# Taylor-feature causal attention followed by a deep windowed-attention feed-forward stack

A Trainium2 kernel in Tile, and a series of changes to it. Each change is traced through the code, then its result is given.

The first loop, `slot(k)`, runs causal attention with a second-order feature map for every batch and group of four heads: PE forms scores and weighted sums, ScalarE squares and forms the inverse roots of the norms, and `attn_out` and `to_state` leave the result in the SBUF tiles `state[b]` (for the last batch, in the first steps of the second loop). The second loop walks `units`, one per layer, batch and block of 128 tokens, as a software pipeline in which `at(t, lag, step)` runs each stage of a unit at a fixed number of steps after its projection. PSUM is shared through the tags `mm` and `tr` with two slots each and `s` with one, and several SBUF tags have a single slot. PE instructions keep the order in which the code writes them; other engines are ordered by tile accesses, slot releases and the edges that `issue_behind` adds.

## The kernel

This version passes the check below.

~~~python
from contextlib import ExitStack
import concourse.bass as bass
import concourse.tile as tile
from concourse import mybir
from concourse._compat import with_exitstack
from concourse.masks import make_identity
F32 = mybir.dt.float32
BF16 = mybir.dt.bfloat16
AF = mybir.ActivationFunctionType
ALU = mybir.AluOpType
AX = mybir.AxisListType
PSUM = bass.MemoryType.PSUM
P = 128
DM = 128
H = 16
FD = 16
HD = 64
W = 32
NEG = -(2.0**100)
EPS = 1e-5
FILL = 16
IN_STEP = 55
@with_exitstack
def sandwich_kernel(ctx: ExitStack, tc: tile.TileContext, ins: dict, out: bass.AP):
    nc = tc.nc
    x_d = ins["L0_attn_hidden_states"]
    B, N, _ = x_d.shape
    NB = N // P
    assert B >= 2
    DEPTH = ins["L0_ffn_Wqkv"].shape[0]
    INNER = H * HD
    DI = ins["L0_ffn_W2"].shape[1]
    CH = [(c, min(P, DI - c)) for c in range(0, DI, P)]
    NCH = len(CH)
    const = ctx.enter_context(tc.tile_pool(name="const", bufs=1))
    ident = const.tile([P, P], F32, tag="ident", name="ident")
    make_identity(nc, ident)
    identb = const.tile([P, P], BF16, tag="identb", name="identb")
    nc.vector.tensor_copy(identb, ident)
    eps = const.tile([P, 1], F32, tag="eps", name="eps")
    nc.vector.memset(eps, EPS)
    dram = ctx.enter_context(tc.tile_pool(name="dram", bufs=1, space=bass.MemoryType.DRAM))
    x1 = [dram.tile([P, NB, DM], F32, tag=f"x1_{b}", name=f"x1_{b}") for b in range(B)]
    state = [const.tile([P, N + 1], F32, tag=f"state_{b}", name=f"state_{b}") for b in range(B)]
    for b in range(B):
        nc.vector.memset(state[b][HD:P, 0:1], 0.0)
    NV = 3 * DEPTH + 2 * NCH * DEPTH
    vec = const.tile([P, NV + 1], F32, tag="vec", name="vec")
    g_c, b_c, b2_c = (vec[:, i * DEPTH : (i + 1) * DEPTH] for i in range(3))
    b1_c = vec[:, 3 * DEPTH : NV].rearrange("p (c l) -> p c l", l=DEPTH)
    gw = vec[:, NV : NV + 1]
    mask = const.tile([P, 2 * W], BF16, tag="mask", name="mask")
    mask0 = const.tile([P, 2 * W], BF16, tag="mask0", name="mask0")
    each = const.tile([2 * W, P], BF16, tag="each", name="each")
    for a in range(2):
        for w in range(4):
            nc.vector.tensor_copy(
                each[W * a : W * (a + 1), W * w : W * (w + 1)], ident[W * a : W * (a + 1), W * a : W * (a + 1)]
            )
    def transposed(ps, src, rows, cols):
        nc.tensor.transpose(ps[:cols, :rows], src, ident[:rows, :rows])
    tables, exps, divisions, copies = [], [], [], []
    def log_and_exp(behind):
        ld = nc.scalar.preload_act_table_set("natural_log_exp_and_others")
        if behind is not None:
            issue_behind(ld, behind)
        tables.append(ld)
    def gelu_only():
        ld = nc.scalar.preload_act_table_set("gelu_and_others")
        issue_behind(ld, exps[-1])
        tables.append(ld)
    def issue_behind(later, earlier):
        tc.add_manual_dep(
            later.ins, earlier.ins.name,
            mybir.DependencyInfo(mybir.DependencyClass.NoSync, mybir.DependencyReason.DATA),
            reason="order on an engine",
        )
    def inverse_root(dst, src, bias=0.0):
        ln = nc.scalar.activation(dst, src, AF.Ln, bias=bias)
        issue_behind(ln, tables[-1])
        exps.append(nc.scalar.activation(dst, dst, AF.Exp, scale=-0.5))
    def layer_norm(pool, dst, src, nb, by_log=False):
        st = pool.tile([P, nb, 6], F32, tag="ln_st", name="ln_st")
        mv = pool.tile([P, nb, 2], F32, tag="ln_mv", name="ln_mv")
        rs = pool.tile([P, nb], F32, tag="ln_rs", name="ln_rs")
        for j in range(nb):
            nc.vector.bn_stats(st[:, j, :], src[:, j, :])
        for j in range(nb):
            nc.vector.bn_aggr(mv[:, j, :], st[:, j, :])
        if by_log:
            inverse_root(rs, mv[:, :, 1], eps)
        else:
            nc.vector.tensor_scalar(rs, mv[:, :, 1], EPS, None, ALU.add)
            nc.scalar.activation(rs, rs, AF.Sqrt)
            nc.vector.reciprocal(rs, rs)
        for j in range(nb):
            nc.vector.tensor_scalar(
                dst[:, j, :], src[:, j, :], mv[:, j, 0:1], rs[:, j : j + 1], ALU.subtract, ALU.mult
            )
    psum = ctx.enter_context(tc.tile_pool(name="psum", bufs=2, space=PSUM))
    wl = ctx.enter_context(tc.tile_pool(name="wl", bufs=2))
    f2 = ctx.enter_context(tc.tile_pool(name="f2", bufs=2))
    f3 = ctx.enter_context(tc.tile_pool(name="f3", bufs=3))
    f1 = ctx.enter_context(tc.tile_pool(name="f1", bufs=1))
    HF = HD // 2
    NP = H // 2
    NQ = H // 4
    xin = {}
    def load_x(b):
        t = f2.tile([P, NP, W + P], F32, tag="kT", name=f"xin_{b}")
        xin[b] = t.rearrange("p a b -> p (a b)")[:, : NB * DM].rearrange("p (n d) -> p n d", d=DM)
        nc.sync.dma_start(xin[b], x_d[b].rearrange("(n p) d -> p n d", p=P))
    tw = wl.tile([P, 3, 2, 512], F32, tag="wqkv", name="tw")
    a_w = ins["attn_w"].rearrange("p (t s c) -> p t s c", t=3, s=2)
    nc.sync.dma_start(tw[:, 0], a_w[:, 0])
    load_x(0)
    nc.sync.dma_start(tw[:, 1], a_w[:, 1])
    nc.sync.dma_start(tw[:, 2], a_w[:, 2])
    nc.sync.dma_start(vec, ins["vectors"])
    wqk = tw[:, 0]
    wvT = tw[:, 1].rearrange("p s c -> p (s c)")
    woT = tw[:, 2].rearrange("p s (c d) -> p (s c) d", d=DM)
    keep = const.tile([P, P], F32, tag="keep", name="keep")
    nc.gpsimd.memset(keep, 1.0)
    nc.gpsimd.affine_select(
        out=keep, in_=keep, compare_op=ALU.is_ge, fill=0.0, base=0, pattern=[[1, P]], channel_multiplier=-1,
    )
    same = const.tile([P, P], F32, tag="same", name="same")
    nc.vector.memset(same, 0.0)
    for a in range(2):
        nc.vector.memset(same[HD * a : HD * (a + 1), HD * a : HD * (a + 1)], 1.0)
    eps4 = const.tile([P, 1], F32, tag="eps4", name="eps4")
    nc.vector.memset(eps4, 4.0 * EPS)
    t = f3.tile([P, 2, 512], F32, tag="v0", name="tri")
    tri = t.rearrange("p a b -> p (a b)")[:, : 2 * P].rearrange("p (a b) -> p a b", b=P)
    nc.gpsimd.memset(tri, 0.0)
    nc.gpsimd.affine_select(
        out=tri[:, 0, :], in_=tri[:, 0, :], compare_op=ALU.is_ge, fill=NEG,
        base=0, pattern=[[1, P]], channel_multiplier=-1,
    )
    nc.gpsimd.affine_select(
        out=tri[:, 1, :], in_=tri[:, 1, :], compare_op=ALU.is_ge, fill=NEG,
        base=0, pattern=[[-1, P]], channel_multiplier=1,
    )
    for qd in range(4):
        r = slice(qd * W, (qd + 1) * W)
        nc.vector.tensor_copy(mask[r].rearrange("p (s j) -> p s j", s=2), tri[r, :, r])
    nc.vector.tensor_copy(mask0, mask)
    nc.vector.memset(mask0[0:W, 0:W], NEG)
    NG = NQ * B
    bt = [dict() for _ in range(B)]
    gr = [dict() for _ in range(NG)]
    def norm_in(b):
        if b + 1 < B:
            load_x(b + 1)
        bt[b]["xl"] = xl = f1.tile([P, NB, DM], F32, tag="xn", name=f"xl_{b}")
        layer_norm(f2, xl, xin.pop(b), NB, by_log=True)
    def in_by_features(b):
        xl = bt[b].pop("xl")
        ps = psum.tile([P, NB, P], F32, tag="tr", name="tr")
        for j in range(NB):
            transposed(ps[:, j, :], xl[:, j, :], P, P)
        bt[b]["xlT"] = xlT = f2.tile([P, N], F32, tag="ge", name=f"xlT_{b}")
        nc.scalar.copy(xlT, ps.rearrange("p a b -> p (a b)"))
        cb = f2.tile([P, NB], F32, tag="cb", name=f"cb_{b}")
        nc.vector.memset(cb[:, 0:1], 0.0)
        nc.vector.tensor_reduce(cb[:, 1:NB], ps[:, : NB - 1, :], AX.X, ALU.add)
        for j in range(2, NB):
            nc.vector.tensor_tensor(cb[:, j : j + 1], cb[:, j : j + 1], cb[:, j - 1 : j], ALU.add)
        bt[b]["cb"] = cb
    def sums_before(b):
        ps = psum.tile([P, NP, NB], F32, tag="tr", name="vs")
        for c in range(NP):
            nc.tensor.matmul(ps[:, c, :], wvT[:, c * P : (c + 1) * P], bt[b]["cb"], start=True, stop=True)
        bt[b]["vs"] = vs = f2.tile([P, NP, NB], F32, tag="vs", name=f"vs_{b}")
        nc.vector.tensor_copy(vs, ps)
    def project_qk(G):
        b, g = divmod(G, NQ)
        gr[G]["qk"] = qk = f2.tile([P, 2, N], F32, tag="pe", name=f"tqk_{G}")
        for s in range(2):
            ps = psum.tile([P, N], F32, tag="tr", name="qk")
            nc.tensor.matmul(ps, wqk[:, s, g * P : (g + 1) * P], bt[b]["xlT"], start=True, stop=True)
            nc.scalar.copy(qk[:, s], ps)
    def project_v(G):
        b, g = divmod(G, NQ)
        gr[G]["v"] = v = f3.tile([P, NB, 4 * HD], F32, tag="v0", name=f"tv_{G}")
        for j0 in range(0, NB, 2):
            ps = psum.tile([P, 2, 4 * HD], F32, tag="tr", name="vv")
            for j in range(2):
                nc.tensor.matmul(
                    ps[:, j], bt[b]["xlT"][:, (j0 + j) * P : (j0 + j + 1) * P],
                    wvT[:, g * 4 * HD : (g + 1) * 4 * HD], start=True, stop=True,
                )
            nc.vector.tensor_copy(v[:, j0 : j0 + 2], ps)
    STEPS = [[0], [1], [2, 3]]
    steps = [(G, s) for G in range(NG) for s in range(len(STEPS))]
    def squares(k):
        G, s = steps[k]
        qk = gr[G]["qk"]
        sc = [psum.tile([P, 2, N], F32, tag="mm", name="sc") for _ in range(2)]
        at_, places = 0, []
        for m in STEPS[s]:
            n = N - m * P
            for h in range(4):
                r = slice(32 * h, 32 * h + 32)
                nc.tensor.matmul(
                    sc[h // 2][:, h % 2, at_ : at_ + n],
                    qk[r, 1, m * P : (m + 1) * P], qk[r, 0, m * P :], start=True, stop=True,
                    skip_group_check=True,
                )
            places.append((m, at_, n))
            at_ += n
        am = f2.tile([P, 4, 512], F32, tag=("qk", "v2")[k % 2], name="am")
        for i in range(2):
            nc.scalar.activation(
                am[:, 2 * i : 2 * i + 2, :at_], sc[i][:, :, :at_], AF.Square, bias=1.0, scale=0.25
            )
        for m, o, n in places:
            nc.vector.scalar_tensor_tensor(
                am[:, :, o : o + P], am[:, :, o : o + P], 1.0,
                keep.unsqueeze(1).to_broadcast([P, 4, P]), ALU.add, ALU.mult,
            )
        gr[G]["am", s] = am, places
    def weigh(k):
        G, s = steps[k]
        b, g = divmod(G, NQ)
        if s == 0:
            gr[G]["y"] = psum.tile([P, 2, N], F32, tag="s", name="y", bufs=1)
        y, v = gr[G]["y"], gr[G]["v"]
        am, places = gr[G].pop(("am", s))
        for m, o, n in places:
            for h in range(4):
                r = slice(HD * (h % 2), HD * (h % 2 + 1))
                nc.tensor.matmul(
                    y[r, h // 2, m * P :], v[:, m, h * HD : (h + 1) * HD], am[:, h, o : o + n],
                    start=(m == 0), stop=(m == NB - 1), skip_group_check=True,
                )
        if s == len(STEPS) - 1:
            yT = f2.tile([P, 2, NB, P], F32, tag="sq", name="yT")
            with tc.high_priority():
                for i in range(2):
                    nc.vector.tensor_tensor(
                        yT[:, i], y[:, i].rearrange("p (n m) -> p n m", m=P),
                        bt[b]["vs"][:, 2 * g + i, :].unsqueeze(2).to_broadcast([P, NB, P]), ALU.add,
                    )
            ysq = f2.tile([P, 2, N], F32, tag="t1", name="ysq")
            nc.scalar.activation(ysq, yT.rearrange("p a n m -> p a (n m)"), AF.Square)
            gr[G]["yT"], gr[G]["ysq"] = yT, ysq
    def head_norm(G):
        yT, ysq = gr[G].pop("yT"), gr[G].pop("ysq")
        rs = f2.tile([P, 2, N], F32, tag="t2", name="rs")
        for i in range(2):
            ps = psum.tile([P, N], F32, tag="tr", name="ms")
            nc.tensor.matmul(ps, same, ysq[:, i], start=True, stop=True)
            ln = nc.scalar.activation(rs[:, i], ps, AF.Ln, bias=eps4, scale=1.0 / HD)
            issue_behind(ln, tables[-1])
        exps.append(nc.scalar.activation(rs, rs, AF.Exp, scale=-0.5))
        gr[G]["yn"] = yn = f1.tile([P, 2, N], F32, tag=("qT", "pT", "on", "oT")[G % NQ], name="yn")
        nc.vector.scalar_tensor_tensor(
            yn.rearrange("p a n -> p (a n)"), yT.rearrange("p a n m -> p (a n m)"), gw,
            rs.rearrange("p a n -> p (a n)"), ALU.mult, ALU.mult,
        )
    def attn_out(b):
        po = psum.tile([P, NB, DM], F32, tag="tr", name="po")
        for nb in range(NB):
            for c in range(NP):
                nc.tensor.matmul(
                    po[:, nb, :], gr[NQ * b + c // 2]["yn"][:, c % 2, nb * P : (nb + 1) * P], woT[:, c, :],
                    start=(c == 0), stop=(c == NP - 1),
                )
        xr = f1.tile([P, NB, DM], F32, tag="xr", name="xr")
        nc.sync.dma_start(xr, x_d[b].rearrange("(n p) d -> p n d", p=P))
        t = f1.tile([P, NCH, N], F32, tag="gT", name="ao")
        ao = t[:, 0].rearrange("p (n d) -> p n d", d=DM)
        layer_norm(f2, ao, po, NB, by_log=True)
        nc.gpsimd.tensor_tensor(xr, xr, ao, ALU.add)
        nc.sync.dma_start(x1[b], xr)
        t = f1.tile([P, N], F32, tag="xnT", name="xs")
        bt[b]["xs"] = xs = t.rearrange("p (n d) -> p n d", d=DM)
        layer_norm(f2, xs, xr, NB, by_log=True)
    def to_state(b):
        xs = bt[b].pop("xs")
        ps = psum.tile([P, NB, P], F32, tag="tr", name="tr")
        for j in range(NB):
            transposed(ps[:, j, :], xs[:, j, :], P, P)
        pf = ps.rearrange("p a b -> p (a b)")
        for a in range(2):
            r = slice(HD * a, HD * (a + 1))
            nc.vector.tensor_copy(state[b][r, a : N + a], pf[r])
    def slot(k):
        G, ph = divmod(k, len(STEPS))
        b, g = divmod(G, NQ)
        if k < len(steps):
            squares(k)
        if ph == 0 and 0 <= G - 2 < NG:
            head_norm(G - 2)
        if ph == 1 and G + 1 < NG:
            project_qk(G + 1)
        if ph == 2 and G + 1 < NG:
            project_v(G + 1)
        if g == 0 and ph == 1 and b + 1 < B:
            norm_in(b + 1)
        if g == 1 and ph == 0 and b + 1 < B:
            in_by_features(b + 1)
        if g == 1 and ph == 1 and b + 1 < B:
            sums_before(b + 1)
        if g == 1 and ph == 2 and b >= 1 and k < len(steps):
            attn_out(b - 1)
        if g == 2 and ph == 2 and b >= 1 and k < len(steps):
            to_state(b - 1)
        if 0 <= k - 2 < len(steps):
            weigh(k - 2)
    rot = const.tile([P, 4, NB, HD], F32, tag="rot", name="rot")
    nc.sync.dma_start(rot, ins["rotary"].rearrange("k (n p) d -> p k n d", p=P))
    qks = const.tile([P, 2, DEPTH, HD], F32, tag="qks", name="qks")
    for s, nm in enumerate(("q_scale", "k_scale")):
        nc.sync.dma_start(
            qks[:, s].rearrange("p l d -> p (l d)"),
            ins[f"L0_ffn_{nm}"].rearrange("l d -> (l d)").partition_broadcast(P),
        )
    def load_layer(l):
        wqkv = wl.tile([P, 3, 2, 512], F32, tag="wqkv", name=f"wqkv_{l}")
        nc.sync.dma_start(
            wqkv, ins["L0_ffn_Wqkv"][l].rearrange("p (t s c) -> p t s c", t=3, s=2)
        )
        wo = wl.tile([P, NP, DM], F32, tag="wo", name=f"wo_{l}")
        nc.sync.dma_start(wo, ins["L0_ffn_Wo"][l].rearrange("(c p) d -> p c d", p=P))
        w1 = wl.tile([P, 2 * DI], F32, tag="w1", name=f"w1_{l}")
        nc.sync.dma_start(w1, ins["L0_ffn_W1"][l])
        w2 = wl.tile([P, NCH, DM], F32, tag="w2", name=f"w2_{l}")
        for c, (c0, cn) in enumerate(CH):
            nc.sync.dma_start(w2[:cn, c, :], ins["L0_ffn_W2"][l, c0 : c0 + cn, :])
        tab = wl.tile([P, 4, NB, HD], F32, tag="tab", name=f"tab_{l}")
        for s in range(2):
            sc = qks[:, s, l, :]
            nc.gpsimd.tensor_tensor(
                tab[:, 2 * s], rot[:, 2 * s], sc.unsqueeze(1).to_broadcast([P, NB, HD]), ALU.mult
            )
            for a, o in ((0, HF), (HF, 0)):
                nc.gpsimd.tensor_tensor(
                    tab[:, 2 * s + 1, :, a : a + HF],
                    rot[:, 2 * s + 1, :, a : a + HF],
                    sc[:, o : o + HF].unsqueeze(1).to_broadcast([P, NB, HF]),
                    ALU.mult,
                )
        return dict(wqkv=wqkv, wo=wo, w1=w1, w2=w2, tab=tab)
    def proj(u, s):
        L, b, j = u["L"], u["b"], u["j"]
        wqkv, tab = L["wqkv"], L["tab"]
        lhs = state[b][:, j * P : (j + 1) * P]
        if s == 0:
            u["ss"] = f2.tile([P, 2, H], F32, tag="ss", name="ss")
            u["qk"] = f2.tile([P, 2, H, 2, HF], F32, tag="qk", name="qk")
        ss, qk = u["ss"], u["qk"]
        ps = psum.tile([P, 2, H, HF], F32, tag="mm", name="mm")
        for a in range(2):
            nc.tensor.matmul(
                ps[:, a].rearrange("p h d -> p (h d)"), lhs, wqkv[:, s, a, :], start=True, stop=True
            )
        sq = f2.tile([P, H, 2, HF], F32, tag="sq", name="sq")
        t1 = f2.tile([P, 2, H, HF], F32, tag="t1", name="t1")
        t2 = f2.tile([P, 2, H, HF], F32, tag="t2", name="t2")
        def turned(a):
            nc.vector.tensor_tensor(
                t2[:, a], ps[:, 1 - a],
                tab[:, 2 * s + 1, j, HF * a : HF * (a + 1)].unsqueeze(1).to_broadcast([P, H, HF]),
                ALU.mult,
            )
        def straight():
            nc.vector.tensor_tensor(
                t1, ps,
                tab[:, 2 * s, j, :].rearrange("p (a d) -> p a d", a=2).unsqueeze(2)
                .to_broadcast([P, 2, H, HF]),
                ALU.mult,
            )
        def squared(a):
            nc.scalar.activation(sq[:, :, a, :], ps[:, a], AF.Square)
        turned(0)
        turned(1)
        straight()
        squared(0)
        squared(1)
        u["sq", s] = sq
        nc.gpsimd.tensor_tensor(qk[:, s].rearrange("p h a d -> p a h d"), t1, t2, ALU.add)
    def sum_squares(u, s):
        su = nc.vector.tensor_reduce(
            u["ss"][:, s], u["sq", s].rearrange("p h a d -> p h (a d)"), AX.X, ALU.add
        )
        if divisions:
            issue_behind(su, divisions[-1])
    def unit_length(u):
        ss, qk = u["ss"], u["qk"]
        inverse_root(ss, ss)
        nc.gpsimd.tensor_scalar(ss, ss, 1e12, None, ALU.min)
        for i in range(2):
            t = qk[:, i].rearrange("p h a d -> p h (a d)")
            nc.gpsimd.tensor_tensor(
                t, t, ss[:, i, :].unsqueeze(2).to_broadcast([P, H, HD]), ALU.mult
            )
    def values(u):
        L, b, j = u["L"], u["b"], u["j"]
        lhs = state[b][:, j * P : (j + 1) * P]
        v0 = f3.tile([P, 2, 512], F32, tag="v0", name="v0")
        ps = psum.tile([P, 2, 512], F32, tag="mm", name="mm")
        for p in range(2):
            nc.tensor.matmul(ps[:, p, :], lhs, L["wqkv"][:, 2, p, :], start=True, stop=True)
        u["v0"], u["v0ps"] = v0, ps
    def spread(u):
        j, v0 = u["j"], u["v0"]
        cp = nc.scalar.copy(v0, u.pop("v0ps"))
        if copies:
            issue_behind(cp, copies[-1])
        v2 = f2.tile([P, 4, 512], F32, tag="v2", name="v2")
        for p in range(2):
            if j == 0:
                nc.gpsimd.memset(v2[HD * p : HD * p + W, 0, :], 0.0)
            else:
                nc.sync.dma_start(v2[HD * p : HD * p + W, 0, :], u["B"]["v0"][P - W : P, p, :])
            nc.sync.dma_start(v2[HD * p + W : HD * (p + 1), 0, :], v0[0:W, p, :])
            for w in range(1, 4):
                nc.sync.dma_start(
                    v2[HD * p : HD * (p + 1), w, :], v0[W * (w - 1) : W * (w + 1), p, :]
                )
        u["B"]["v0"] = v0
        u["v2"] = v2
    def by_features(u, c):
        j, qk, B_ = u["j"], u["qk"], u["B"]
        if c == 0:
            u["qT"] = f1.tile([P, NP, P], F32, tag="qT", name="qT")
            if j == 0:
                B_["kT"] = f2.tile([P, NP, W + P], F32, tag="kT", name="kT")
                nc.gpsimd.memset(B_["kT"][:, :, :W], 0.0)
            u["kT"] = B_["kT"]
        for s in range(2):
            ps = psum.tile([P, 4, P], F32, tag="tr", name="tr")
            for i in range(4):
                h0 = 2 * (c + i)
                transposed(ps[:, i, :], qk[:, s, h0 : h0 + 2].rearrange("p h a d -> p (h a d)"), P, P)
            dst = u["qT"][:, c : c + 4, :] if s == 0 else u["kT"][:, c : c + 4, W:]
            with tc.high_priority():
                copies.append(nc.scalar.copy(dst, ps))
        if c == NP - 4 and j < NB - 1:
            B_["kT"] = f2.tile([P, NP, W + P], F32, tag="kT", name="kT")
            nc.gpsimd.tensor_copy(B_["kT"][:, :, :W], u["kT"][:, :, P:])
    def scores(u):
        qT, kT = u["qT"], u["kT"]
        sp = psum.tile([P, 2, NP, 2 * W], F32, tag="s", name="sp", bufs=1)
        for p in range(2):
            r = slice(W * p, W * (p + 1))
            lhs, mk = (identb, mask0) if u["j"] == 0 else (each[r], mask[r])
            nc.tensor.matmul(
                sp[:, p], lhs, mk.unsqueeze(1).to_broadcast([lhs.shape[0], NP, 2 * W]),
                start=True, stop=False, skip_group_check=True,
            )
        for pair in range(NP):
            for w in range(4):
                for p in range(2):
                    nc.tensor.matmul(
                        sp[W * w : W * (w + 1), p, pair, :],
                        qT[HD * p : HD * (p + 1), pair, W * w : W * (w + 1)],
                        kT[HD * p : HD * (p + 1), pair, W * w : W * (w + 2)],
                        start=False, stop=True, skip_group_check=True,
                    )
        mx = f2.tile([P, 2, NP], F32, tag="mx", name="mx")
        with tc.high_priority():
            nc.vector.tensor_reduce(mx, sp, AX.X, ALU.max, negate=True)
        pe = f2.tile([P, NP, 2, 2 * W], F32, tag="pe", name="pe")
        for pair in range(NP):
            for p in range(2):
                ex = nc.scalar.activation(
                    pe[:, pair, p, :], sp[:, p, pair, :], AF.Exp, bias=mx[:, p, pair : pair + 1]
                )
                issue_behind(ex, tables[-1])
        exps.append(ex)
        su = f2.tile([P, NP, 2], F32, tag="su", name="su")
        nc.vector.tensor_reduce(su, pe, AX.X, ALU.add)
        nc.vector.reciprocal(su, su)
        u["pe"], u["su"] = pe, su
    def by_keys(u):
        pe = u["pe"]
        u["pT"] = pT = f1.tile([P, NP, P], F32, tag="pT", name="pT")
        for c in range(0, NP, 4):
            ps = psum.tile([P, 4, P], F32, tag="tr", name="tr")
            for i in range(4):
                transposed(ps[:, i, :], pe[:, c + i].rearrange("p a k -> p (a k)"), P, P)
            with tc.high_priority():
                nc.scalar.copy(pT[:, c : c + 4, :], ps)
    def weigh_values(u):
        v2, pT, su = u["v2"], u["pT"], u["su"]
        po = psum.tile([P, 2, NP, HD], F32, tag="s", name="po", bufs=1)
        for pair in range(NP):
            for w in range(4):
                for p in range(2):
                    r = slice(HD * p, HD * (p + 1))
                    nc.tensor.matmul(
                        po[W * w : W * (w + 1), p, pair, :],
                        pT[r, pair, W * w : W * (w + 1)],
                        v2[r, w, HD * pair : HD * (pair + 1)],
                        start=True, stop=True,
                    )
        u["on"] = on = f1.tile([P, NP, 2, HD], F32, tag="on", name="on")
        with tc.high_priority():
            dv = nc.vector.tensor_tensor(
                on.rearrange("t c p d -> t p c d"), po,
                su.rearrange("t c p -> t p c").unsqueeze(3).to_broadcast([P, 2, NP, HD]), ALU.mult,
            )
        divisions.append(dv)
    def out_by_features(u):
        on = u["on"]
        u["oT"] = oT = f1.tile([P, NP, P], F32, tag="oT", name="oT")
        for c in range(0, NP, 4):
            ps = psum.tile([P, 4, P], F32, tag="tr", name="tr")
            for i in range(4):
                transposed(ps[:, i, :], on[:, c + i].rearrange("p a d -> p (a d)"), P, P)
            with tc.high_priority():
                nc.scalar.copy(oT[:, c : c + 4, :], ps)
    def out_project(u):
        L, b, j, oT = u["L"], u["b"], u["j"], u["oT"]
        py = psum.tile([P, P], F32, tag="tr", name="py")
        for c in range(NP):
            nc.tensor.matmul(py, L["wo"][:, c, :], oT[:, c, :], start=(c == 0), stop=(c == NP - 1))
        for a in range(2):
            r = slice(HD * a, HD * (a + 1))
            sl = state[b][r, j * P + a : (j + 1) * P + a]
            with tc.high_priority():
                nc.vector.tensor_tensor(sl, py[r], sl, ALU.add)
    def feed_norm(u):
        b = u["b"]
        ps = psum.tile([P, NB, P], F32, tag="mm", name="nx")
        for j in range(NB):
            transposed(ps[:, j, :], state[b][:, j * P : (j + 1) * P], P, P)
        u["xn"] = xn = f1.tile([P, NB, DM], F32, tag="xn", name="xn")
        layer_norm(f2, xn, ps, NB, by_log=True)
    def feed_hidden(u, c):
        L, l, xnT, gT = u["L"], u["l"], u["xnT"], u["gT"]
        w1 = L["w1"]
        c0, cn = CH[c]
        pg = psum.tile([P, 2, N], F32, tag="mm", name="mm")
        nc.tensor.matmul(pg[:cn, 0], w1[:, DI + c0 : DI + c0 + cn], xnT, start=True, stop=True)
        nc.tensor.addr_align(FILL)
        nc.tensor.matmul(pg[:cn, 1], w1[:, c0 : c0 + cn], xnT, start=True, stop=True)
        if c < NCH - 1:
            nc.tensor.addr_align(FILL)
        ge = f2.tile([P, N], F32, tag="ge", name="ge")
        gelu = nc.scalar.activation(ge[:cn], pg[:cn, 0], AF.Gelu, bias=b1_c[:cn, NCH + c, l : l + 1])
        with tc.high_priority():
            nc.vector.scalar_tensor_tensor(
                gT[:cn, c, :], pg[:cn, 1], b1_c[:cn, c, l : l + 1], ge[:cn], ALU.add, ALU.mult
            )
        issue_behind(gelu, tables[-1])
        if c == NCH - 1:
            log_and_exp(gelu)
    def feed_first(u):
        l, xn = u["l"], u["xn"]
        ps = psum.tile([P, NB, P], F32, tag="tr", name="tr")
        for j in range(NB):
            transposed(ps[:, j, :], xn[:, j, :], P, P)
        u["xnT"] = xnT = f1.tile([P, N], F32, tag="xnT", name="xnT")
        with tc.high_priority():
            nc.vector.tensor_scalar(
                xnT, ps.rearrange("p a b -> p (a b)"), g_c[:, l : l + 1], b_c[:, l : l + 1], ALU.mult, ALU.add
            )
    def feed_middle(u):
        u["gT"] = f1.tile([P, NCH, N], F32, tag="gT", name="gT")
        for c in range(NCH):
            feed_hidden(u, c)
    def feed_last(u):
        L, l, b, gT = u["L"], u["l"], u["b"], u["gT"]
        py = psum.tile([P, N], F32, tag="mm", name="py")
        for c, (c0, cn) in enumerate(CH):
            nc.tensor.matmul(
                py, L["w2"][:cn, c, :], gT[:cn, c, :], start=(c == 0), stop=(c == NCH - 1)
            )
        last = l == DEPTH - 1
        if last:
            fs = f1.tile([P, N], F32, tag="xnT", name="fs")
        for a in range(2):
            r = slice(HD * a, HD * (a + 1))
            sl = state[b][r, a : N + a]
            nc.vector.scalar_tensor_tensor(
                fs[r] if last else sl, py[r], b2_c[r, l : l + 1], sl, ALU.add, ALU.add
            )
        if last:
            ps = psum.tile([P, NB, P], F32, tag="tr", name="tr")
            for j in range(NB):
                transposed(ps[:, j, :], fs[:, j * P : (j + 1) * P], P, P)
            fo = f1.tile([P, NB, DM], F32, tag="xn", name="fo")
            layer_norm(f2, fo, ps, NB, by_log=True)
            xr = f1.tile([P, NB, DM], F32, tag="xr", name="xr")
            nc.sync.dma_start(xr, x1[b])
            nc.gpsimd.tensor_tensor(fo, fo, xr, ALU.add)
            nc.sync.dma_start(out[b].rearrange("(n p) d -> p n d", p=P), fo)
    log_and_exp(None)
    units = []
    for l in range(DEPTH):
        for b in range(B):
            whole = {}
            units += [dict(l=l, b=b, j=j, B=whole) for j in range(NB)]
    layers = {}
    def at(t, lag, step, *args, ends=False):
        if 0 <= t - lag < len(units) and (not ends or units[t - lag]["j"] == NB - 1):
            step(units[t - lag], *args)
    with tc.manual_schedule(engines={mybir.EngineType.PE}):
        norm_in(0)
        in_by_features(0)
        project_qk(0)
        project_v(0)
        sums_before(0)
        layers[0] = load_layer(0)
        for k in range(len(steps) + 2):
            slot(k)
        for t in range(len(units) + 7):
            if t < len(units):
                u = units[t]
                if u["l"] not in layers:
                    layers[u["l"]] = load_layer(u["l"])
                u["L"] = layers[u["l"]]
            gelus = 0 <= t - 5 < len(units) and units[t - 5]["j"] == NB - 1
            if gelus:
                gelu_only()
            at(t, 0, proj, 0)
            at(t, 3, out_project)
            at(t, 0, proj, 1)
            if t % NB == 1 and NB < t <= len(units) - NB * (B - 1):
                nc.tensor.addr_align(128, offset=IN_STEP)
            at(t, 2, by_keys)
            if t == 0:
                head_norm(NG - 1)
            at(t, 1, by_features, 0)
            at(t, 2, weigh_values)
            at(t, 0, values)
            if t == 1:
                attn_out(B - 1)
            if t == 3:
                to_state(B - 1)
            at(t, 0, sum_squares, 0)
            at(t, 0, sum_squares, 1)
            if not gelus:
                at(t, 0, unit_length)
            at(t, 1, by_features, 4)
            at(t, 0, spread)
            at(t, 3, feed_norm, ends=True)
            at(t, 4, feed_first, ends=True)
            at(t, 5, feed_middle, ends=True)
            if gelus:
                at(t, 0, unit_length)
            at(t, 6, feed_last, ends=True)
            at(t, 1, scores)
            at(t, 2, out_by_features)
def _rotary(n):
    import numpy as np
    f = np.float32
    half = np.arange(0, HD, 2, dtype=f)
    inv_freq = f(1.0) / f(10000.0) ** (half / f(HD))
    t = np.arange(n, dtype=f)
    ang = t[:, None] * inv_freq[None, :]
    base = (half + f(0.4 * HD)) / f(1.4 * HD)
    power = (t - f(n // 2)) / f(W // 2)
    scale = base[None, :] ** power[:, None]
    scale = np.concatenate([scale, scale], -1)
    cos = np.concatenate([np.cos(ang), np.cos(ang)], -1)
    sin = np.concatenate([-np.sin(ang), np.sin(ang)], -1)
    inv = f(1.0) / scale
    return np.stack([f(8.0) * cos * scale, f(8.0) * sin * scale, cos * inv, sin * inv]).astype(f)
def _vectors(given):
    import numpy as np
    cols = [given[f"L0_ffn_{nm}"].T for nm in ("ln_g", "ln_b", "b2")]
    b1 = given["L0_ffn_b1"]
    di = b1.shape[1] // 2
    for s in range(2):
        for c in range(0, di, P):
            n = min(P, di - c)
            part = np.zeros((P, b1.shape[0]), np.float32)
            part[:n] = b1[:, s * di + c : s * di + c + n].T
            cols.append(part)
    cols.append(np.tile(given["L0_attn_g_weight"], 2)[:, None])
    return np.ascontiguousarray(np.concatenate(cols, 1))
def _attn_weights(given):
    import numpy as np
    parts = []
    for nm in ("Wq", "Wk"):
        w = given[f"L0_attn_{nm}"].reshape(H, FD, DM)
        parts.append(np.pad(w, ((0, 0), (0, FD), (0, 0))).reshape(2 * FD * H, DM).T)
    parts.append(given["L0_attn_Wv"].T)
    parts.append(given["L0_attn_Wo"].T.reshape(H // 2, P, DM).transpose(1, 0, 2).reshape(P, H // 2 * DM))
    return np.ascontiguousarray(np.concatenate(parts, 1))
_INS = [
    "L0_attn_hidden_states", "L0_attn_Wq", "L0_attn_Wk", "L0_attn_Wv", "L0_attn_Wo", "L0_attn_g_weight",
    "L0_ffn_Wqkv", "L0_ffn_q_scale", "L0_ffn_k_scale", "L0_ffn_Wo", "L0_ffn_ln_g", "L0_ffn_ln_b",
    "L0_ffn_W1", "L0_ffn_b1", "L0_ffn_W2", "L0_ffn_b2",
]
def kernel(**inputs):
    import numpy as np
    import concourse.bacc as bacc
    from concourse.bass_utils import run_bass_kernel_spmd
    nc = bacc.Bacc("TRN2", target_bir_lowering=False, num_devices=1)
    given = {name: np.ascontiguousarray(inputs[name]) for name in _INS}
    w = given["L0_ffn_Wqkv"]
    d, m, _ = w.shape
    w = w.reshape(d, m, 3, H * HD)
    wq = w[:, :, :2].reshape(d, m, 2, H, 2, HD // 2).transpose(0, 1, 2, 4, 3, 5).reshape(d, m, 2, H * HD)
    wv = w[:, :, 2:].reshape(d, m, 1, H // 2, 2, HD).transpose(0, 1, 2, 4, 3, 5).reshape(d, m, 1, H * HD)
    given["L0_ffn_Wqkv"] = np.ascontiguousarray(np.concatenate([wq, wv], 2).reshape(d, m, 3 * H * HD))
    given["rotary"] = _rotary(given["L0_attn_hidden_states"].shape[1])
    given["vectors"] = _vectors(given)
    given["attn_w"] = _attn_weights(given)
    for nm in ("attn_Wq", "attn_Wk", "attn_Wv", "attn_Wo", "attn_g_weight",
               "ffn_ln_g", "ffn_ln_b", "ffn_b1", "ffn_b2"):
        del given[f"L0_{nm}"]
    arrays, aps = {}, {}
    for name, a in given.items():
        arrays[f"in_{name}_dram"] = a
        aps[name] = nc.dram_tensor(
            f"in_{name}_dram", a.shape, mybir.dt.from_np(a.dtype), kind="ExternalInput"
        ).ap()
    shape = given["L0_attn_hidden_states"].shape
    out = nc.dram_tensor("out_0_dram", shape, F32, kind="ExternalOutput").ap()
    with tile.TileContext(nc) as tc:
        sandwich_kernel(tc, aps, out)
    r = run_bass_kernel_spmd(nc, [arrays], core_ids=[0])
    return r.results[0]["out_0_dram"]
~~~

## The check

Each version is built for the chip and then run in the instruction-level simulator with its race detector on. The run must end, and the outputs must be finite and agree with the reference within bounds. A version can fail by a data race (a PSUM bank conflict among them), a semaphore race, a deadlock, NaN or inf, wrong values, a read of memory that it has not written, or a refusal by the build. The simulator fills memory that was never written with NaN and refuses most reads of bytes that still belong to an earlier tile. Tile gives a tile its slot at its first write; tiles of one tag take their slots in the order in which the code first writes them, while other ready work may be reordered; a deadlock over slots is found when the kernel is built.

## Change 1, to the kernel above

This one passes the check and is taken as given; a later change starts from it.

~~~diff
--- before.py
+++ after.py
@@ -621,8 +621,6 @@
             at(t, 0, proj, 0)
             at(t, 3, out_project)
             at(t, 0, proj, 1)
-            if t % NB == 1 and NB < t <= len(units) - NB * (B - 1):
-                nc.tensor.addr_align(128, offset=IN_STEP)
             at(t, 2, by_keys)
             if t == 0:
                 head_norm(NG - 1)
~~~

## Change 2, on top of change 1

~~~diff
--- before.py
+++ after.py
@@ -18,8 +18,6 @@
 W = 32
 NEG = -(2.0**100)
 EPS = 1e-5
-FILL = 16
-IN_STEP = 55
 @with_exitstack
 def sandwich_kernel(ctx: ExitStack, tc: tile.TileContext, ins: dict, out: bass.AP):
     nc = tc.nc
@@ -51,15 +49,9 @@
     gw = vec[:, NV : NV + 1]
     mask = const.tile([P, 2 * W], BF16, tag="mask", name="mask")
     mask0 = const.tile([P, 2 * W], BF16, tag="mask0", name="mask0")
-    each = const.tile([2 * W, P], BF16, tag="each", name="each")
-    for a in range(2):
-        for w in range(4):
-            nc.vector.tensor_copy(
-                each[W * a : W * (a + 1), W * w : W * (w + 1)], ident[W * a : W * (a + 1), W * a : W * (a + 1)]
-            )
     def transposed(ps, src, rows, cols):
         nc.tensor.transpose(ps[:cols, :rows], src, ident[:rows, :rows])
-    tables, exps, divisions, copies = [], [], [], []
+    tables, exps, divisions = [], [], []
     def log_and_exp(behind):
         ld = nc.scalar.preload_act_table_set("natural_log_exp_and_others")
         if behind is not None:
@@ -404,12 +396,7 @@
         ps = psum.tile([P, 2, 512], F32, tag="mm", name="mm")
         for p in range(2):
             nc.tensor.matmul(ps[:, p, :], lhs, L["wqkv"][:, 2, p, :], start=True, stop=True)
-        u["v0"], u["v0ps"] = v0, ps
-    def spread(u):
-        j, v0 = u["j"], u["v0"]
-        cp = nc.scalar.copy(v0, u.pop("v0ps"))
-        if copies:
-            issue_behind(cp, copies[-1])
+        nc.scalar.copy(v0, ps)
         v2 = f2.tile([P, 4, 512], F32, tag="v2", name="v2")
         for p in range(2):
             if j == 0:
@@ -438,18 +425,17 @@
                 transposed(ps[:, i, :], qk[:, s, h0 : h0 + 2].rearrange("p h a d -> p (h a d)"), P, P)
             dst = u["qT"][:, c : c + 4, :] if s == 0 else u["kT"][:, c : c + 4, W:]
             with tc.high_priority():
-                copies.append(nc.scalar.copy(dst, ps))
+                nc.scalar.copy(dst, ps)
         if c == NP - 4 and j < NB - 1:
             B_["kT"] = f2.tile([P, NP, W + P], F32, tag="kT", name="kT")
             nc.gpsimd.tensor_copy(B_["kT"][:, :, :W], u["kT"][:, :, P:])
     def scores(u):
         qT, kT = u["qT"], u["kT"]
+        mk = mask0 if u["j"] == 0 else mask
         sp = psum.tile([P, 2, NP, 2 * W], F32, tag="s", name="sp", bufs=1)
         for p in range(2):
-            r = slice(W * p, W * (p + 1))
-            lhs, mk = (identb, mask0) if u["j"] == 0 else (each[r], mask[r])
             nc.tensor.matmul(
-                sp[:, p], lhs, mk.unsqueeze(1).to_broadcast([lhs.shape[0], NP, 2 * W]),
+                sp[:, p], identb, mk.unsqueeze(1).to_broadcast([P, NP, 2 * W]),
                 start=True, stop=False, skip_group_check=True,
             )
         for pair in range(NP):
@@ -537,10 +523,7 @@
         c0, cn = CH[c]
         pg = psum.tile([P, 2, N], F32, tag="mm", name="mm")
         nc.tensor.matmul(pg[:cn, 0], w1[:, DI + c0 : DI + c0 + cn], xnT, start=True, stop=True)
-        nc.tensor.addr_align(FILL)
         nc.tensor.matmul(pg[:cn, 1], w1[:, c0 : c0 + cn], xnT, start=True, stop=True)
-        if c < NCH - 1:
-            nc.tensor.addr_align(FILL)
         ge = f2.tile([P, N], F32, tag="ge", name="ge")
         gelu = nc.scalar.activation(ge[:cn], pg[:cn, 0], AF.Gelu, bias=b1_c[:cn, NCH + c, l : l + 1])
         with tc.high_priority():
@@ -624,19 +607,17 @@
             at(t, 2, by_keys)
             if t == 0:
                 head_norm(NG - 1)
-            at(t, 1, by_features, 0)
-            at(t, 2, weigh_values)
             at(t, 0, values)
             if t == 1:
                 attn_out(B - 1)
             if t == 3:
                 to_state(B - 1)
-            at(t, 0, sum_squares, 0)
+            at(t, 1, by_features, 0)
+            at(t, 2, weigh_values)
             at(t, 0, sum_squares, 1)
             if not gelus:
                 at(t, 0, unit_length)
             at(t, 1, by_features, 4)
-            at(t, 0, spread)
             at(t, 3, feed_norm, ends=True)
             at(t, 4, feed_first, ends=True)
             at(t, 5, feed_middle, ends=True)
~~~

The change drops the `addr_align` fills, `each` and `copies`, folds `spread` into `values`, masks through `identb`, and rearranges the steps of the main loop. Two things are to be checked: whether `identb` times the full `mask` or `mask0` gives every row of `sp` its mask, and whether both halves of `ss` are written by `sum_squares` before `unit_length` reads them.

`identb` is a copy of the whole 128 by 128 identity. Four copies of 32 rows fill all 128 rows and 64 columns of `mask`; `mask0` copies it and sets its corner to `NEG`. A matmul computes `lhsT.T @ rhs`, so row r of `sp[:, p]` receives row r of the mask, repeated NP = 8 times: 512 columns, one bank, with `start=True`. Every row gets its mask.

`proj` allocates `u["ss"]` as `[P, 2, H]`, 32 columns. Its only writer ahead of `unit_length` is `sum_squares`, which fills the 16 columns of `u["ss"][:, s]`. The loop's line `at(t, 0, sum_squares, 0)` has gone, and only `at(t, 0, sum_squares, 1)` remains. `u["sq", 0]` is stored and never read, and columns 0 to 15 have no writer ahead of `unit_length`.

At t = 0 `gelus` is false, so `unit_length` runs `inverse_root(ss, ss)`, whose Ln reads all 32 columns. Half of `ss` is unwritten there. On a chip, stale bytes would scale the queries wrongly.

Verdict: it reads memory that it has not written, or goes out of bounds.

Result: the version read memory that it had not written, or went out of bounds.

~~~text
RuntimeError: Attempt to read data for sbuf tensor ss_3714 (id: 445) accessed memory that's partially uninitialized
~~~

## Change 3, to the kernel above

~~~diff
--- before.py
+++ after.py
@@ -438,7 +438,7 @@
                 transposed(ps[:, i, :], qk[:, s, h0 : h0 + 2].rearrange("p h a d -> p (h a d)"), P, P)
             dst = u["qT"][:, c : c + 4, :] if s == 0 else u["kT"][:, c : c + 4, W:]
             with tc.high_priority():
-                copies.append(nc.scalar.copy(dst, ps))
+                nc.scalar.copy(dst, ps)
         if c == NP - 4 and j < NB - 1:
             B_["kT"] = f2.tile([P, NP, W + P], F32, tag="kT", name="kT")
             nc.gpsimd.tensor_copy(B_["kT"][:, :, :W], u["kT"][:, :, P:])
~~~

The change stops `by_features` from appending its PSUM copies to `copies`, while `spread` goes on consulting that list. Two things are to be checked: whether `spread` behaves properly for whatever `copies` holds at each call, and whether data dependencies and slot releases alone order the copy of `v0ps` into `v0` against the PE and the DMAs into `v2`.

`copies` is created empty, and the edited line held its only append, so it is empty at every call of `spread`. `if copies:` is then false, `copies[-1]` is never evaluated and no edge is added. The edge that disappears was a NoSync edge between two ScalarE copies on different tiles: one writes `kT`, the other `v0`. It carried no data.

Both matmuls of `values` write the tile kept as `u["v0ps"]`, and the copy reads all of it, so it waits for both; its end releases the `mm` slot. `v0` has three slots. The tile three steps back was read by its own unit's DMAs and by the next unit's through `u["B"]["v0"]`, both from earlier steps. The DMAs into `v2` read `v0`, so they wait for the copy. `v2` has two slots, and the tile two units back is last read by `weigh_values`, written before `spread` in the same step. Every wait points to earlier PE work.

Verdict: it passes the check.

Result: the version passed the check.

## Change 4, on top of change 3

~~~diff
--- before.py
+++ after.py
@@ -18,8 +18,6 @@
 W = 32
 NEG = -(2.0**100)
 EPS = 1e-5
-FILL = 16
-IN_STEP = 55
 @with_exitstack
 def sandwich_kernel(ctx: ExitStack, tc: tile.TileContext, ins: dict, out: bass.AP):
     nc = tc.nc
@@ -51,15 +49,9 @@
     gw = vec[:, NV : NV + 1]
     mask = const.tile([P, 2 * W], BF16, tag="mask", name="mask")
     mask0 = const.tile([P, 2 * W], BF16, tag="mask0", name="mask0")
-    each = const.tile([2 * W, P], BF16, tag="each", name="each")
-    for a in range(2):
-        for w in range(4):
-            nc.vector.tensor_copy(
-                each[W * a : W * (a + 1), W * w : W * (w + 1)], ident[W * a : W * (a + 1), W * a : W * (a + 1)]
-            )
     def transposed(ps, src, rows, cols):
         nc.tensor.transpose(ps[:cols, :rows], src, ident[:rows, :rows])
-    tables, exps, divisions, copies = [], [], [], []
+    tables, exps, divisions = [], [], []
     def log_and_exp(behind):
         ld = nc.scalar.preload_act_table_set("natural_log_exp_and_others")
         if behind is not None:
@@ -380,13 +372,15 @@
         straight()
         squared(0)
         squared(1)
-        u["sq", s] = sq
+        u["sq"] = sq
+        if s == 0:
+            sum_squares(u, 0)
         nc.gpsimd.tensor_tensor(qk[:, s].rearrange("p h a d -> p a h d"), t1, t2, ALU.add)
     def sum_squares(u, s):
         su = nc.vector.tensor_reduce(
-            u["ss"][:, s], u["sq", s].rearrange("p h a d -> p h (a d)"), AX.X, ALU.add
+            u["ss"][:, s], u["sq"].rearrange("p h a d -> p h (a d)"), AX.X, ALU.add
         )
-        if divisions:
+        if s == 1 and divisions:
             issue_behind(su, divisions[-1])
     def unit_length(u):
         ss, qk = u["ss"], u["qk"]
@@ -404,12 +398,7 @@
         ps = psum.tile([P, 2, 512], F32, tag="mm", name="mm")
         for p in range(2):
             nc.tensor.matmul(ps[:, p, :], lhs, L["wqkv"][:, 2, p, :], start=True, stop=True)
-        u["v0"], u["v0ps"] = v0, ps
-    def spread(u):
-        j, v0 = u["j"], u["v0"]
-        cp = nc.scalar.copy(v0, u.pop("v0ps"))
-        if copies:
-            issue_behind(cp, copies[-1])
+        nc.scalar.copy(v0, ps)
         v2 = f2.tile([P, 4, 512], F32, tag="v2", name="v2")
         for p in range(2):
             if j == 0:
@@ -444,12 +433,11 @@
             nc.gpsimd.tensor_copy(B_["kT"][:, :, :W], u["kT"][:, :, P:])
     def scores(u):
         qT, kT = u["qT"], u["kT"]
+        mk = mask0 if u["j"] == 0 else mask
         sp = psum.tile([P, 2, NP, 2 * W], F32, tag="s", name="sp", bufs=1)
         for p in range(2):
-            r = slice(W * p, W * (p + 1))
-            lhs, mk = (identb, mask0) if u["j"] == 0 else (each[r], mask[r])
             nc.tensor.matmul(
-                sp[:, p], lhs, mk.unsqueeze(1).to_broadcast([lhs.shape[0], NP, 2 * W]),
+                sp[:, p], identb, mk.unsqueeze(1).to_broadcast([P, NP, 2 * W]),
                 start=True, stop=False, skip_group_check=True,
             )
         for pair in range(NP):
@@ -537,10 +525,7 @@
         c0, cn = CH[c]
         pg = psum.tile([P, 2, N], F32, tag="mm", name="mm")
         nc.tensor.matmul(pg[:cn, 0], w1[:, DI + c0 : DI + c0 + cn], xnT, start=True, stop=True)
-        nc.tensor.addr_align(FILL)
         nc.tensor.matmul(pg[:cn, 1], w1[:, c0 : c0 + cn], xnT, start=True, stop=True)
-        if c < NCH - 1:
-            nc.tensor.addr_align(FILL)
         ge = f2.tile([P, N], F32, tag="ge", name="ge")
         gelu = nc.scalar.activation(ge[:cn], pg[:cn, 0], AF.Gelu, bias=b1_c[:cn, NCH + c, l : l + 1])
         with tc.high_priority():
@@ -621,24 +606,20 @@
             at(t, 0, proj, 0)
             at(t, 3, out_project)
             at(t, 0, proj, 1)
-            if t % NB == 1 and NB < t <= len(units) - NB * (B - 1):
-                nc.tensor.addr_align(128, offset=IN_STEP)
             at(t, 2, by_keys)
             if t == 0:
                 head_norm(NG - 1)
-            at(t, 1, by_features, 0)
-            at(t, 2, weigh_values)
             at(t, 0, values)
             if t == 1:
                 attn_out(B - 1)
             if t == 3:
                 to_state(B - 1)
-            at(t, 0, sum_squares, 0)
+            at(t, 1, by_features, 0)
+            at(t, 2, weigh_values)
             at(t, 0, sum_squares, 1)
             if not gelus:
                 at(t, 0, unit_length)
             at(t, 1, by_features, 4)
-            at(t, 0, spread)
             at(t, 3, feed_norm, ends=True)
             at(t, 4, feed_first, ends=True)
             at(t, 5, feed_middle, ends=True)
~~~

The change reduces queries' squares inside `proj`, folds `spread` into `values`, masks through `identb`, drops the fills, and puts `values` before `by_features` and `weigh_values`. Two things are to be checked: whether each `sum_squares` call reads the `sq` tile of its own `s`, and whether a new `v2` can wait for the slot that a later `weigh_values` releases without blocking the PE.

`proj` with s = 0 stores `u["sq"] = sq` and at once calls `sum_squares(u, 0)`, which reads that tile into `ss[:, 0]`. `sum_squares` is defined further down but before the loop runs, so the name resolves. `proj` with s = 1 then replaces `u["sq"]`, and the loop's `sum_squares, 1` reads the new tile into `ss[:, 1]`. Only `out_project` of another unit stands between the two `proj` calls. Both halves of `ss` are written from their own squares before `unit_length`.

`v2` has two slots, held at step t by units t-1 and t-2. The writers of the new `v2` are a GpSimd memset and DMAs on the sync queue; none is on PE. PE issues the two matmuls of `values`, then `by_features` of unit t-1 and `weigh_values` of unit t-2, and none of these reads the new `v2`. Besides its matmuls, the copy into `v0` needs only the slot of the `v0` tile of three units back, whose DMAs belong to earlier steps. `weigh_values` therefore finishes, frees a slot, and the DMAs proceed.

Verdict: it passes the check.

Result: the version passed the check.

## Change 5, to the kernel above

~~~diff
--- before.py
+++ after.py
@@ -19,7 +19,7 @@
 NEG = -(2.0**100)
 EPS = 1e-5
 FILL = 16
-IN_STEP = 55
+IN_STEP = 98
 @with_exitstack
 def sandwich_kernel(ctx: ExitStack, tc: tile.TileContext, ins: dict, out: bass.AP):
     nc = tc.nc
@@ -59,7 +59,7 @@
             )
     def transposed(ps, src, rows, cols):
         nc.tensor.transpose(ps[:cols, :rows], src, ident[:rows, :rows])
-    tables, exps, divisions, copies = [], [], [], []
+    tables, exps, divisions, copies, pcopies, maxima = [], [], [], [], [], []
     def log_and_exp(behind):
         ld = nc.scalar.preload_act_table_set("natural_log_exp_and_others")
         if behind is not None:
@@ -67,7 +67,7 @@
         tables.append(ld)
     def gelu_only():
         ld = nc.scalar.preload_act_table_set("gelu_and_others")
-        issue_behind(ld, exps[-1])
+        issue_behind(ld, pcopies[-1])
         tables.append(ld)
     def issue_behind(later, earlier):
         tc.add_manual_dep(
@@ -79,7 +79,7 @@
         ln = nc.scalar.activation(dst, src, AF.Ln, bias=bias)
         issue_behind(ln, tables[-1])
         exps.append(nc.scalar.activation(dst, dst, AF.Exp, scale=-0.5))
-    def layer_norm(pool, dst, src, nb, by_log=False):
+    def layer_norm(pool, dst, src, nb, by_log=False, later=False):
         st = pool.tile([P, nb, 6], F32, tag="ln_st", name="ln_st")
         mv = pool.tile([P, nb, 2], F32, tag="ln_mv", name="ln_mv")
         rs = pool.tile([P, nb], F32, tag="ln_rs", name="ln_rs")
@@ -93,10 +93,16 @@
             nc.vector.tensor_scalar(rs, mv[:, :, 1], EPS, None, ALU.add)
             nc.scalar.activation(rs, rs, AF.Sqrt)
             nc.vector.reciprocal(rs, rs)
-        for j in range(nb):
-            nc.vector.tensor_scalar(
-                dst[:, j, :], src[:, j, :], mv[:, j, 0:1], rs[:, j : j + 1], ALU.subtract, ALU.mult
-            )
+        def last(behind=None):
+            for j in range(nb):
+                t = nc.vector.tensor_scalar(
+                    dst[:, j, :], src[:, j, :], mv[:, j, 0:1], rs[:, j : j + 1], ALU.subtract, ALU.mult
+                )
+                if behind is not None:
+                    issue_behind(t, behind)
+        if later:
+            return last
+        last()
     psum = ctx.enter_context(tc.tile_pool(name="psum", bufs=2, space=PSUM))
     wl = ctx.enter_context(tc.tile_pool(name="wl", bufs=2))
     f2 = ctx.enter_context(tc.tile_pool(name="f2", bufs=2))
@@ -423,7 +429,7 @@
                 )
         u["B"]["v0"] = v0
         u["v2"] = v2
-    def by_features(u, c):
+    def by_features(u, c, which=(0, 1)):
         j, qk, B_ = u["j"], u["qk"], u["B"]
         if c == 0:
             u["qT"] = f1.tile([P, NP, P], F32, tag="qT", name="qT")
@@ -431,7 +437,7 @@
                 B_["kT"] = f2.tile([P, NP, W + P], F32, tag="kT", name="kT")
                 nc.gpsimd.memset(B_["kT"][:, :, :W], 0.0)
             u["kT"] = B_["kT"]
-        for s in range(2):
+        for s in which if isinstance(which, tuple) else (which,):
             ps = psum.tile([P, 4, P], F32, tag="tr", name="tr")
             for i in range(4):
                 h0 = 2 * (c + i)
@@ -439,7 +445,7 @@
             dst = u["qT"][:, c : c + 4, :] if s == 0 else u["kT"][:, c : c + 4, W:]
             with tc.high_priority():
                 copies.append(nc.scalar.copy(dst, ps))
-        if c == NP - 4 and j < NB - 1:
+        if c == NP - 4 and s == 1 and j < NB - 1:
             B_["kT"] = f2.tile([P, NP, W + P], F32, tag="kT", name="kT")
             nc.gpsimd.tensor_copy(B_["kT"][:, :, :W], u["kT"][:, :, P:])
     def scores(u):
@@ -463,7 +469,7 @@
                     )
         mx = f2.tile([P, 2, NP], F32, tag="mx", name="mx")
         with tc.high_priority():
-            nc.vector.tensor_reduce(mx, sp, AX.X, ALU.max, negate=True)
+            maxima.append(nc.vector.tensor_reduce(mx, sp, AX.X, ALU.max, negate=True))
         pe = f2.tile([P, NP, 2, 2 * W], F32, tag="pe", name="pe")
         for pair in range(NP):
             for p in range(2):
@@ -484,7 +490,7 @@
             for i in range(4):
                 transposed(ps[:, i, :], pe[:, c + i].rearrange("p a k -> p (a k)"), P, P)
             with tc.high_priority():
-                nc.scalar.copy(pT[:, c : c + 4, :], ps)
+                pcopies.append(nc.scalar.copy(pT[:, c : c + 4, :], ps))
     def weigh_values(u):
         v2, pT, su = u["v2"], u["pT"], u["su"]
         po = psum.tile([P, 2, NP, HD], F32, tag="s", name="po", bufs=1)
@@ -516,7 +522,7 @@
                 nc.scalar.copy(oT[:, c : c + 4, :], ps)
     def out_project(u):
         L, b, j, oT = u["L"], u["b"], u["j"], u["oT"]
-        py = psum.tile([P, P], F32, tag="tr", name="py")
+        py = psum.tile([P, P], F32, tag="s", name="py", bufs=1)
         for c in range(NP):
             nc.tensor.matmul(py, L["wo"][:, c, :], oT[:, c, :], start=(c == 0), stop=(c == NP - 1))
         for a in range(2):
@@ -530,7 +536,9 @@
         for j in range(NB):
             transposed(ps[:, j, :], state[b][:, j * P : (j + 1) * P], P, P)
         u["xn"] = xn = f1.tile([P, NB, DM], F32, tag="xn", name="xn")
-        layer_norm(f2, xn, ps, NB, by_log=True)
+        u["normed"] = layer_norm(f2, xn, ps, NB, by_log=True, later=True)
+    def feed_normed(u):
+        u.pop("normed")(maxima[-1])
     def feed_hidden(u, c):
         L, l, xnT, gT = u["L"], u["l"], u["xnT"], u["gT"]
         w1 = L["w1"]
@@ -616,18 +624,21 @@
                     layers[u["l"]] = load_layer(u["l"])
                 u["L"] = layers[u["l"]]
             gelus = 0 <= t - 5 < len(units) and units[t - 5]["j"] == NB - 1
-            if gelus:
-                gelu_only()
             at(t, 0, proj, 0)
-            at(t, 3, out_project)
             at(t, 0, proj, 1)
             if t % NB == 1 and NB < t <= len(units) - NB * (B - 1):
                 nc.tensor.addr_align(128, offset=IN_STEP)
             at(t, 2, by_keys)
+            if gelus:
+                gelu_only()
+            at(t, 3, out_project)
             if t == 0:
                 head_norm(NG - 1)
+            if t == 1:
+                attn_out(B - 1)
             at(t, 1, by_features, 0)
             at(t, 2, weigh_values)
+            at(t, 1, by_features, 4, 0)
             at(t, 0, values)
             if t == 1:
                 attn_out(B - 1)
@@ -637,7 +648,7 @@
             at(t, 0, sum_squares, 1)
             if not gelus:
                 at(t, 0, unit_length)
-            at(t, 1, by_features, 4)
+            at(t, 1, by_features, 4, 1)
             at(t, 0, spread)
             at(t, 3, feed_norm, ends=True)
             at(t, 4, feed_first, ends=True)
@@ -646,6 +657,7 @@
                 at(t, 0, unit_length)
             at(t, 6, feed_last, ends=True)
             at(t, 1, scores)
+            at(t, 3, feed_normed, ends=True)
             at(t, 2, out_by_features)
 def _rotary(n):
     import numpy as np
~~~

The change splits `by_features`, defers the end of `feed_norm`, moves `py` to tag `s`, reorders the gelu load and `out_project`, and adds an `attn_out` call at step 1. Two things are to be checked: whether `py`, `po` and `sp` can take the single `s` slot in turn, and whether every `attn_out` call can get a `tr` slot while `qT` awaits `yn`'s release.

Each step writes `out_project`, `weigh_values`, `scores` in that order, so the one `s` slot goes to `py`, `po`, `sp`. `py` is released by two adds into `state`, `po` by the division into `on`, `sp` by the maximum and 16 Exps. All of these are off PE and need no later matmul, so this slot rotates.

At t = 1, after the two `proj`, PE has: `attn_out`, `by_features` with c = 0 (s = 0, then 1), `by_features` with c = 4 and s = 0, `values`, `attn_out` again. The single `qT` slot is held by the `yn` of the last batch's first head group, and both `attn_out` calls read it.

The c = 0, s = 0 transposes take one `tr` slot; their copy writes `qT` and waits for `yn`. The s = 1 tile is copied to `kT` and freed, and c = 4, s = 0 takes that slot; its copy also writes `qT`. Both `tr` slots are now held. The second `attn_out` needs a `tr` slot for `po`; `po` waits for `qT`, `qT` for `yn`, and `yn` for that `po`. The circle is closed.

Verdict: it deadlocks.

Result: the version deadlocked.

~~~text
DeadlockException: Deadlock detected!
Tile tab_2_21709 (needed by I-21710, InstTensorTensor from kernel.py::342) is waiting for a slot of tag 'tab' of pool 'wl' (bufs=2); all of that tag's slots are held by tab_0_227, tab_1_12580.
Tile wqkv_1_12570 (needed by I-12571, InstDMACopy from kernel.py::329) is waiting for a slot of tag 'wqkv' of pool 'wl' (bufs=2); all of that tag's slots are held by tw_120, wqkv_0_217.
Tile wo_2_21701 (needed by I-21702, InstDMACopy from kernel.py::333) is waiting for a slot of tag 'wo' of pool 'wl' (bufs=2); all of that tag's slots are held by wo_0_219, wo_1_12572.
Tile w1_2_21703 (needed by I-21704, InstDMACopy from kernel.py::335) is waiting for a slot of tag 'w1' of pool 'wl' (bufs=2); all of that tag's slots are held by w1_0_221, w1_1_12574.
[cut]
~~~

## Change 6, to the kernel above

~~~diff
--- before.py
+++ after.py
@@ -19,7 +19,7 @@
 NEG = -(2.0**100)
 EPS = 1e-5
 FILL = 16
-IN_STEP = 55
+IN_STEP = 98
 @with_exitstack
 def sandwich_kernel(ctx: ExitStack, tc: tile.TileContext, ins: dict, out: bass.AP):
     nc = tc.nc
@@ -59,7 +59,7 @@
             )
     def transposed(ps, src, rows, cols):
         nc.tensor.transpose(ps[:cols, :rows], src, ident[:rows, :rows])
-    tables, exps, divisions, copies = [], [], [], []
+    tables, exps, divisions, copies, pcopies, maxima = [], [], [], [], [], []
     def log_and_exp(behind):
         ld = nc.scalar.preload_act_table_set("natural_log_exp_and_others")
         if behind is not None:
@@ -67,7 +67,7 @@
         tables.append(ld)
     def gelu_only():
         ld = nc.scalar.preload_act_table_set("gelu_and_others")
-        issue_behind(ld, exps[-1])
+        issue_behind(ld, pcopies[-1])
         tables.append(ld)
     def issue_behind(later, earlier):
         tc.add_manual_dep(
@@ -79,7 +79,7 @@
         ln = nc.scalar.activation(dst, src, AF.Ln, bias=bias)
         issue_behind(ln, tables[-1])
         exps.append(nc.scalar.activation(dst, dst, AF.Exp, scale=-0.5))
-    def layer_norm(pool, dst, src, nb, by_log=False):
+    def layer_norm(pool, dst, src, nb, by_log=False, later=False):
         st = pool.tile([P, nb, 6], F32, tag="ln_st", name="ln_st")
         mv = pool.tile([P, nb, 2], F32, tag="ln_mv", name="ln_mv")
         rs = pool.tile([P, nb], F32, tag="ln_rs", name="ln_rs")
@@ -93,10 +93,16 @@
             nc.vector.tensor_scalar(rs, mv[:, :, 1], EPS, None, ALU.add)
             nc.scalar.activation(rs, rs, AF.Sqrt)
             nc.vector.reciprocal(rs, rs)
-        for j in range(nb):
-            nc.vector.tensor_scalar(
-                dst[:, j, :], src[:, j, :], mv[:, j, 0:1], rs[:, j : j + 1], ALU.subtract, ALU.mult
-            )
+        def last(behind=None):
+            for j in range(nb):
+                t = nc.vector.tensor_scalar(
+                    dst[:, j, :], src[:, j, :], mv[:, j, 0:1], rs[:, j : j + 1], ALU.subtract, ALU.mult
+                )
+                if behind is not None:
+                    issue_behind(t, behind)
+        if later:
+            return last
+        last()
     psum = ctx.enter_context(tc.tile_pool(name="psum", bufs=2, space=PSUM))
     wl = ctx.enter_context(tc.tile_pool(name="wl", bufs=2))
     f2 = ctx.enter_context(tc.tile_pool(name="f2", bufs=2))
@@ -423,7 +429,7 @@
                 )
         u["B"]["v0"] = v0
         u["v2"] = v2
-    def by_features(u, c):
+    def by_features(u, c, which=(0, 1)):
         j, qk, B_ = u["j"], u["qk"], u["B"]
         if c == 0:
             u["qT"] = f1.tile([P, NP, P], F32, tag="qT", name="qT")
@@ -431,7 +437,7 @@
                 B_["kT"] = f2.tile([P, NP, W + P], F32, tag="kT", name="kT")
                 nc.gpsimd.memset(B_["kT"][:, :, :W], 0.0)
             u["kT"] = B_["kT"]
-        for s in range(2):
+        for s in which if isinstance(which, tuple) else (which,):
             ps = psum.tile([P, 4, P], F32, tag="tr", name="tr")
             for i in range(4):
                 h0 = 2 * (c + i)
@@ -439,7 +445,7 @@
             dst = u["qT"][:, c : c + 4, :] if s == 0 else u["kT"][:, c : c + 4, W:]
             with tc.high_priority():
                 copies.append(nc.scalar.copy(dst, ps))
-        if c == NP - 4 and j < NB - 1:
+        if c == NP - 4 and s == 1 and j < NB - 1:
             B_["kT"] = f2.tile([P, NP, W + P], F32, tag="kT", name="kT")
             nc.gpsimd.tensor_copy(B_["kT"][:, :, :W], u["kT"][:, :, P:])
     def scores(u):
@@ -463,7 +469,7 @@
                     )
         mx = f2.tile([P, 2, NP], F32, tag="mx", name="mx")
         with tc.high_priority():
-            nc.vector.tensor_reduce(mx, sp, AX.X, ALU.max, negate=True)
+            maxima.append(nc.vector.tensor_reduce(mx, sp, AX.X, ALU.max, negate=True))
         pe = f2.tile([P, NP, 2, 2 * W], F32, tag="pe", name="pe")
         for pair in range(NP):
             for p in range(2):
@@ -484,7 +490,7 @@
             for i in range(4):
                 transposed(ps[:, i, :], pe[:, c + i].rearrange("p a k -> p (a k)"), P, P)
             with tc.high_priority():
-                nc.scalar.copy(pT[:, c : c + 4, :], ps)
+                pcopies.append(nc.scalar.copy(pT[:, c : c + 4, :], ps))
     def weigh_values(u):
         v2, pT, su = u["v2"], u["pT"], u["su"]
         po = psum.tile([P, 2, NP, HD], F32, tag="s", name="po", bufs=1)
@@ -516,7 +522,7 @@
                 nc.scalar.copy(oT[:, c : c + 4, :], ps)
     def out_project(u):
         L, b, j, oT = u["L"], u["b"], u["j"], u["oT"]
-        py = psum.tile([P, P], F32, tag="tr", name="py")
+        py = psum.tile([P, P], F32, tag="s", name="py", bufs=1)
         for c in range(NP):
             nc.tensor.matmul(py, L["wo"][:, c, :], oT[:, c, :], start=(c == 0), stop=(c == NP - 1))
         for a in range(2):
@@ -530,7 +536,9 @@
         for j in range(NB):
             transposed(ps[:, j, :], state[b][:, j * P : (j + 1) * P], P, P)
         u["xn"] = xn = f1.tile([P, NB, DM], F32, tag="xn", name="xn")
-        layer_norm(f2, xn, ps, NB, by_log=True)
+        u["normed"] = layer_norm(f2, xn, ps, NB, by_log=True, later=True)
+    def feed_normed(u):
+        u.pop("normed")(maxima[-1])
     def feed_hidden(u, c):
         L, l, xnT, gT = u["L"], u["l"], u["xnT"], u["gT"]
         w1 = L["w1"]
@@ -616,28 +624,29 @@
                     layers[u["l"]] = load_layer(u["l"])
                 u["L"] = layers[u["l"]]
             gelus = 0 <= t - 5 < len(units) and units[t - 5]["j"] == NB - 1
-            if gelus:
-                gelu_only()
             at(t, 0, proj, 0)
-            at(t, 3, out_project)
             at(t, 0, proj, 1)
             if t % NB == 1 and NB < t <= len(units) - NB * (B - 1):
                 nc.tensor.addr_align(128, offset=IN_STEP)
             at(t, 2, by_keys)
+            if gelus:
+                gelu_only()
+            at(t, 3, out_project)
             if t == 0:
                 head_norm(NG - 1)
+            if t == 1:
+                attn_out(B - 1)
             at(t, 1, by_features, 0)
             at(t, 2, weigh_values)
+            at(t, 1, by_features, 4, 0)
             at(t, 0, values)
-            if t == 1:
-                attn_out(B - 1)
             if t == 3:
                 to_state(B - 1)
             at(t, 0, sum_squares, 0)
             at(t, 0, sum_squares, 1)
             if not gelus:
                 at(t, 0, unit_length)
-            at(t, 1, by_features, 4)
+            at(t, 1, by_features, 4, 1)
             at(t, 0, spread)
             at(t, 3, feed_norm, ends=True)
             at(t, 4, feed_first, ends=True)
@@ -646,6 +655,7 @@
                 at(t, 0, unit_length)
             at(t, 6, feed_last, ends=True)
             at(t, 1, scores)
+            at(t, 3, feed_normed, ends=True)
             at(t, 2, out_by_features)
 def _rotary(n):
     import numpy as np
~~~

The change splits `by_features`, defers the end of `feed_norm`, moves `py` to tag `s`, reorders the gelu load and `out_project`, and moves `attn_out` ahead of `by_features`. Two things are to be checked: whether `tr` and `s` slots are always released by work the PE order allows to finish, and whether ordering `gelu_only` behind `pcopies[-1]` leaves each activation its table.

At t = 1 `attn_out(B - 1)` precedes every `by_features` on PE. Its matmuls are the last readers of the `yn` tiles holding `qT`, `pT`, `on` and `oT`, and `layer_norm` releases its own `tr` tile. Later `tr` tiles of `by_features`, `by_keys` and `out_by_features` are freed by copies into `qT`, `kT`, `pT` and `oT`, whose former tiles were read by earlier `scores`, `weigh_values` and `out_project`; those of `to_state`, `feed_first` and `feed_last` are freed by VectorE, whose writes need no later matmul. The `s` slot passes from `py` (two adds) to `po` (the division) to `sp` (maximum and 16 Exps). `nx` waits for `maxima[-1]`, whose `scores` precede the next `proj`.

`by_keys` runs from t = 2 and `gelus` first holds at t = 8, so `pcopies[-1]` exists. It reads transposes of pairs 4 to 7, behind pairs 0 to 3 on PE, so that unit's 16 Exps precede the load. Gelus stay behind `tables[-1]`, and `unit_length` and `scores` come after `log_and_exp(gelu)`. For every other activation, the Trainium skill, ScalarE: Activation LUTs, states that a back-end pass puts a load before each one needing it.

Verdict: it passes the check.

Result: the version passed the check.

## Change 7, on top of change 4

~~~diff
--- before.py
+++ after.py
@@ -609,6 +609,8 @@
             at(t, 2, by_keys)
             if t == 0:
                 head_norm(NG - 1)
+            at(t, 1, by_features, 0)
+            at(t, 2, weigh_values)
             at(t, 0, values)
             if t == 1:
                 attn_out(B - 1)
~~~

The change adds calls of `by_features` with `c` 0 and of `weigh_values` before `values`, while the calls after `to_state` remain. Two things are to be checked: whether the `qT` and `kT` tiles that `scores` reads are completely written after the repeated `by_features`, and whether the repeated calls can obtain their `tr`, `qT`, `kT`, `s` and `on` slots in PE order.

Each `by_features` call with c = 0 allocates a new `qT`, and for j = 0 a new `kT` whose first 32 columns a memset fills. The second call leaves its tiles in `u["qT"]` and `u["kT"]` and writes pairs 0 to 3; `by_features` with c = 4 writes pairs 4 to 7 of the same tiles. For j > 0 both calls write one `kT`, whose head the previous unit copied. `scores` thus reads completely written tiles.

The first `qT` has no reader, so its one slot is free after its copy, and the second takes it. For j = 0 the two `kT` slots hold both tiles, and the unread one is free before c = 4 needs a third. At t = 1 the first `qT` copy waits for `yn`, holding one `tr` slot; the s = 1 tile frees the other, `attn_out` uses it and releases `yn`. The first `po` and `on` are freed by the division alone, so the second call's `po` and `on` follow in the single `s` and `on` slots, and `out_by_features` reads the second `on`.

Verdict: it passes the check.

Result: the version passed the check.
